# A change to a kernel

A Trainium2 kernel in raw Bass. Each change is traced through the code before it is run; then its result is given, and at the end why.

## The inputs

From the reference program:

~~~python
kernel_name = 'mk_seq_preln_d1_jaxref_r8_8492e7'
~~~

The reference program's inputs, by name, type and shape:

~~~text
L0_attn_x: float32 [2, 1024, 128]
L0_attn_h_filter: float32 [4, 128]
L0_attn_g_filter: float32 [4, 128]
L0_attn_h_synth: float32 [4, 128]
L0_attn_g_synth: float32 [4, 128]
L0_attn_norm_gamma: float32 [128]
L0_attn_norm_beta: float32 [128]
L0_ffn_gate_w: float32 [16, 128]
L0_ffn_up_w: float32 [16, 512, 128]
L0_ffn_up_b: float32 [16, 512]
L0_ffn_gw: float32 [16, 512, 128]
L0_ffn_gb: float32 [16, 512]
L0_ffn_down_w: float32 [16, 128, 512]
L0_ffn_down_b: float32 [16, 128]
L0_ffn_sh_gate_w: float32 [256, 128]
L0_ffn_sh_up_w: float32 [256, 128]
L0_ffn_sh_down_w: float32 [128, 256]
~~~

## The kernel

This version passes the check below. Parts that the changes do not touch are left out, as marked.

~~~python
from contextlib import ExitStack
import concourse.bass as bass
from concourse import mybir
ALU = mybir.AluOpType
ACT = mybir.ActivationFunctionType
AX = mybir.AxisListType
F32 = mybir.dt.float32
F16 = mybir.dt.float16
BF16 = mybir.dt.bfloat16
I32 = mybir.dt.int32
U32 = mybir.dt.uint32
U16 = mybir.dt.uint16
P = 128
# ... lines 14 to 16 left out
def wavelet_attention_moe(nc, x, packed, weights, shared, down_b, out):
    NB, SEQ, C = x.shape
    TOK = NB * SEQ
    E, _, KINDS, FT, _ = weights.shape
    SHT = shared.shape[1] // KINDS
    CAP = -(-TOK * 2 // E)
    BLK = TOK // 256
    BPB = BLK // NB
    NT = TOK // P
# ... lines 26 to 28 left out
    CH = CAP // P
    BITS = 30
    AHEAD = 11
    BETWEEN = (2, 2, 2, 2, 2, 2, 2, 2, 1, 1, 1, 1, 1, 0, 0, 0)
    LOW = 16
    HI = 16
    ROUND16 = 1.5 * 2 ** 27
    h_rows = nc.dram_tensor("h_rows", [TOK, ROW], F32)
    ctx = ExitStack()
    with ctx:
        ctx.enter_context(nc.allow_low_precision(reason="exact integers"))
        def sb(name, shape, dt=F32):
            return ctx.enter_context(nc.sbuf_tensor(name, shape, dt))
        def sem(name):
            return ctx.enter_context(nc.semaphore(name))
        bank = [ctx.enter_context(nc.psum_tensor(f"bank{i}", [P, 512], F32)) for i in range(8)]
        ident = sb("ident", [P, P])
        same8 = sb("same8", [P, P])
# ... lines 47 to 55 stand in the diff
        taps = consts[:, 0:16]
        gate_wT = consts[:, 16:32]
        biasT = consts[:, 32:160].rearrange("p (k j e) -> p k j e", k=2, j=FT)
# ... lines 59 to 67 left out
        gate_cT = sb("gate_cT", [P, E])
        x1T = sb("x1T", [P, 2, 512])
        logits = sb("logits", [P, 256])
        x_tok = sb("x_tok", [P, NT, C])
        x1 = sb("x1", [P, NT, C])
        hrow = sb("hrow", [P, NT, ROW])
        hT = sb("hT", [P, NT, P])
        wT = sb("wT", [P, E, KINDS, FT, P])
        area = sb("area", [P, 2048 + 4 * 514 + 2 * 516 + 2 * 514 * 2 + 4 * 258])
        at = [0]
        def carve(n, base=None):
            if base is not None:
                at[0] = base
            a = area[:, at[0]:at[0] + n]
            at[0] += n
            return a
        xn_tok = carve(2048, 0).rearrange("p (i c) -> p i c", i=NT)
        xp = carve(4 * 514).rearrange("p (r b n) -> p r b n", r=2, b=NB)
        l1p = carve(2 * 516).rearrange("p (b n) -> p b n", b=NB)
        h1p = carve(2 * 514).rearrange("p (b n) -> p b n", b=NB)
# ... lines 88 to 108 stand in the diff
        flat_hT = hT[:, :, :].rearrange("p i t -> p (i t)")
        flat_hrow = hrow[:, :, :].rearrange("p i t -> p (i t)")
        gath = flat_hT[:, 0:GBUF * CH * ROW].rearrange("p (s c r) -> p s c r", s=GBUF, c=CH)
# ... lines 112 to 115 left out
        junk = sb("junk", [P, 3, 256], BF16)
        sgate = sb("sgate", [P, 2, 512])
        SGB = 1024 // CAP
        sgate_e = sgate[:, :, :].rearrange("p t n -> p (t n)").rearrange("p (s n) -> p s n", n=CAP)
# ... lines 120 to 126 stand in the diff
        mean_var = sb("mean_var", [P, NT, 2])
        var_eps = sb("var_eps", [P, NT])
        rstd = sb("rstd", [P, NT])
        sum_var = sb("sum_var", [P, NT])
        shift = sb("shift", [P, NT])
        cnt = sb("cnt", [P, 8], BF16)
        neg_half8 = sb("neg_half8", [P, P], BF16)
        below = sb("below", [P, 256], BF16)
        search = sb("search", [P, 16])
        sh_hid = sb("sh_hid", [P, 2, 2, 512])
        sh_up = sb("sh_up", [P, 2, 512])
# ... lines 138 to 146 stand in the diff
        s_shw = sem("s_shw")
        s_ident = sem("s_ident")
        s_pool = sem("s_pool")
        s_masks = sem("s_masks")
# ... lines 151 to 202 left out
        s_cnt = sem("s_cnt")
        s_cand = sem("s_cand")
        s_cnta = sem("s_cnta")
        s_tot = sem("s_tot")
# ... lines 207 to 212 left out
        s_shout = sem("s_shout")
        s_base = sem("s_base")
# ... lines 215 to 229 stand in the diff
        s_xsT = sem("s_xsT")
        s_xs = sem("s_xs")
# ... lines 232 to 255 left out
        LAST = NT // 4 - 1
        def group(g):
            return slice(4 * g, 4 * g + 4)
        SUMS = [group(0), group(1), group(2), slice(NT - 4, NT - 2), slice(NT - 2, NT)]
        def psum_t(i):
            return bank[i // 4][:, (i % 4) * P:(i % 4 + 1) * P]
        def tiles(b):
            return slice(b * NT // NB, (b + 1) * NT // NB)
        ROUNDS = [b for b in range(BITS - LOW - 2, -1, -2)] + [b for b in range(LOW - 2, -1, -2)]
# ... lines 265 to 270 stand in the diff
        @block.sync
        def _(sp):
# ... lines 273 to 282 left out
            for e in range(E):
# ... lines 284 to 293 left out
            for n in range(NT // 4):
                if n < LAST - 1:
                    sp.wait_ge(s_base, n + 1)
                else:
                    sp.wait_ge(s_lastbase, n - LAST + 2)
# ... lines 299 to 301 left out
            sp.wait_ge(s_store, 16 * (NT // 4))
            sp.wait_ge(s_scat, 16 * CH * E)
        @block.gpsimd
        def _(pool):
            step = [0]
            def link(ins):
                step[0] += 1
                ins.then_inc(s_pool, 1)
                pool.wait_ge(s_pool, step[0])
            link(pool.memset(ident[:, :], 0.0))
            pool.affine_select(out=ident[:, :], in_=ident[:, :], compare_op=ALU.not_equal, fill=1.0, base=0,
                               pattern=[[-1, P]], channel_multiplier=1).then_inc(s_ident, 1)
# ... lines 314 to 323 left out
            link(pool.memset(same8[:, :], 1.0))
            link(pool.affine_select(out=same8[:, :], in_=same8[:, :], compare_op=ALU.is_ge, fill=0.0, base=0,
# ... lines 326 to 343 stand in the diff
                      allow_small_or_imprecise_dtypes=True).then_inc(s_masks, 1)
            def norm_scale(n):
# ... lines 346 to 348 left out
            def sum_scale(n):
                w = SUMS[n]
                pool.wait_ge(s_sq, n + 1)
                link(pool.tensor_scalar(sum_var[:, w], sum_var[:, w], 1.0, LN_EPS, ALU.mult, ALU.add))
# ... lines 353 to 358 stand in the diff
                last = pool.tensor_tensor(x_tok[:, i, :], x_tok[:, i, :], beta_bc, ALU.add)
            last.then_inc(s_beta, 1)
# ... lines 361 to 375 left out
            for n in range(LAST):
                for t in range(SHT):
# ... lines 378 to 381 left out
                    for k in range(0, 512, 64):
                        last = pool.tensor_tensor(sh_hid[:, n % 2, t, k:k + 64], sh_up[:, t, k:k + 64],
                                                  sgate[:, t, k:k + 64], ALU.mult)
# ... lines 385 to 403 stand in the diff
                    pool.wait_ge(s_scat, 16 * CH * e)
# ... lines 405 to 411 stand in the diff
                gather(*divmod(chunk, CH))
            chunk = AHEAD
            for e in range(E):
                scatter(e)
                for _ in range(BETWEEN[e]):
                    gather(*divmod(chunk, CH))
                    chunk += 1
        def weigh(act, e):
            act.wait_ge(s_eb, e + 1)
            for c in range(CH):
# ... lines 422 to 424 left out
        def _(act):
            def diagonals(dst, src, scales):
                for k, scale in enumerate(scales):
                    last = act.activation(dst[:, k, :], src, ACT.Copy, scale=scale)
# ... lines 429 to 438 left out
            def keep_xp(b, r):
                act.wait_ge(s_xnT, 2 * b + r + 1)
                act.copy(xp[:, r, b, 1:N1 + 1], bank[2 * b + r][:, :]).then_inc(s_xp, 1)
# ... lines 442 to 445 left out
            act.copy(gate_cT[:, :], bank[6][:, 0:E]).then_inc(s_gc, 1)
# ... lines 447 to 457 left out
            act.copy(h1p[:, 0, 1:N1 + 1], bank[4][:, :]).then_inc(s_h1a, 1)
# ... lines 459 to 463 left out
            act.copy(vT[:, :, 0:C], bank[6][:, :].rearrange("p (k c) -> p k c", k=4)).then_inc(s_vT, 1)
            act.wait_ge(s_qvT, 2)
            act.copy(kT[:, :], bank[7][:, :]).then_inc(s_kT, 1)
            diagonals(diag_c[:, 0:5, :], centre[:, :], [tap_sum(0, k) for k in range(5)])
            act.wait_ge(s_attnT, 2)
            act.copy(ap_[:, 1, 1:N2 + 1], bank[7][:, 0:N2]).then_inc(s_apa, 1)
            def keep_odd(b):
                act.wait_ge(s_up2, b + 1)
                act.copy(r1p[:, b, 2:N1 + 2:2], ODD_BANK[b][:, 0:N2]).then_inc(s_r1a, 1)
# ... lines 473 to 485 left out
            def keep_x1T(g):
                act.wait_ge(s_x1Tp, g + 1)
                act.copy(x1T[:, g % 2, :], bank[6 + g % 2][:, :]).then_inc(s_x1T, 1)
            def keep_hT(g):
                act.wait_ge(s_hTp, g + 1)
                act.copy(hT[:, group(g), :].rearrange("p i t -> p (i t)"), bank[6 + g % 2][:, :]).then_inc(s_hT, 1)
# ... lines 492 to 505 left out
            def keep_down(n):
# ... lines 507 to 509 left out
                act.copy(sh_down[:, :], bank[4][:, :]).then_inc(s_shdn, 1)
            def count_third(r):
# ... lines 512 to 514 left out
                act.activation(below[:, :], keys_of(r), ACT.Sign, bias=search[:, 4:5], scale=-1.0,
                               accum_out=cnt[:, 2:3]).then_inc(s_cnta, 1)
            def keep_shared(n, part):
                t, kind = divmod(part, 2)
                if kind:
                    act.wait_ge(s_shu, SHT * n + t + 1)
                    act.copy(sh_up[:, t, :], bank[2 + t][:, :]).then_inc(s_shupe, 1)
# ... lines 522 to 526 left out
            def keep_part(r):
                n, part = divmod(r, PERIOD)
# ... lines 529 to 532 left out
            for r in range(len(ROUNDS)):
                count_third(r)
                if r == 0:
                    act.activation(hrow[:, :, C:ROW].rearrange("p (k r) e -> p k r e", r=2),
                                   logits[:, :].rearrange("p (r e k) -> p k r e", r=2, e=E), ACT.Sigmoid).then_inc(s_hrow, 1)
# ... lines 538 to 542 left out
                if r == PERIOD:
                    features((4 * LAST, 4 * LAST + 1))
                if r == PERIOD + 1:
                    features((4 * LAST + 2,))
                if r == PERIOD + 2:
                    features((4 * LAST + 3,)).then_inc(s_hna, 1)
# ... lines 549 to 556 stand in the diff
                e, j = divmod(q, FT)
                act.wait_ge(s_gu, q + 1)
# ... lines 559 to 564 left out
            weigh(act, E - 1)
        @block.vector
        def _(dve):
            step = [0]
            def link(ins):
                step[0] += 1
                ins.then_inc(s_dve, 1)
                dve.wait_ge(s_dve, step[0])
            def row_stats(n, src):
# ... lines 574 to 578 left out
                link(last)
                for i in range(w.start, w.stop):
                    last = dve.bn_aggr(mean_var[:, i, :], stats[:, i, :])
                link(last)
                dve.tensor_scalar(var_eps[:, w], mean_var[:, w, 1], LN_EPS, None, ALU.add).then_inc(s_stats, 1)
            def norm_shift(n):
                w = norm_tiles_of(n)
                dve.wait_ge(s_rstd, n)
                dve.scalar_tensor_tensor(shift[:, w], mean_var[:, w, 0], -1.0, rstd[:, w], ALU.mult, ALU.mult).then_inc(s_shift, 1)
            def norm_tiles(those, dst, src):
                for i in those:
# ... lines 590 to 596 stand in the diff
            dve.wait_ge(s_const, 16)
            syn = taps[:, 8:16].rearrange("p (f k) -> p f k", f=2)
# ... lines 599 to 606 left out
            for b in range(NB):
                dve.wait_ge(s_xp, 2 * b + 2)
                dst = l1p[:, b, 1:N1 + 1]
                for k, (r, o) in enumerate(PHASE):
                    src = xp[:, r, b, o:o + N1]
                    if k == 0:
                        ins = dve.tensor_scalar(dst, src, taps[:, 0:1], None, ALU.mult)
                    else:
                        ins = dve.scalar_tensor_tensor(dst, src, taps[:, k:k + 1], dst, ALU.mult, ALU.add)
# ... lines 616 to 627 left out
            def high1(k):
                r, o = PHASE[k]
                dst, src = h1p[:, 1, 1:N1 + 1], xp[:, r, 1, o:o + N1]
# ... lines 631 to 647 left out
            dve.wait_ge(s_masks, 1)
# ... lines 649 to 652 left out
            dve.tensor_tensor(kvz[:, :, 0:C], kv[:, :, 0:C],
                              same8[:, :].unsqueeze(1).to_broadcast([P, NB, P]), ALU.mult).then_inc(s_kvm, 1)
# ... lines 655 to 661 left out
            for b in range(NB):
                dve.tensor_tensor(attn_tok[:, b, :, :].rearrange("p t (h d) -> p t h d", d=HEAD),
                                  nd[b][:, :, 0:C].rearrange("p t (h d) -> p t h d", d=HEAD),
                                  rden[:, b, :, :].unsqueeze(3).to_broadcast([P, N2 // P, C // HEAD, HEAD]),
                                  ALU.mult).then_inc(s_attn, 1)
# ... lines 667 to 669 left out
            def finish_even(b):
                dve.wait_ge((s_apv, s_apa)[b], 1)
                dst = r1p[:, b, 1:N1 + 1:2]
                for k, o in TAPS[0]:
                    ins = dve.scalar_tensor_tensor(dst, ap_[:, b, o:o + N2], tap_sum(0, k), dst, ALU.mult, ALU.add)
# ... lines 675 to 690 left out
            def block_out(g):
                for n in (g,) if g < LAST else (3, 4):
                    w = SUMS[n]
                    dve.wait_ge(s_sumrstd, n + 1)
                    if g == LAST:
                        dve.wait_ge(s_sq, LAST + 2)
# ... lines 697 to 719 left out
            dve.wait_ge(s_rstd, norm_no("x1", LAST))
            dve.wait_ge(s_logit, 1)
            dve.tensor_tensor(logits[:, :].rearrange("p (r e k) -> p r e k", r=2, e=E),
                              bank[4][:, 0:256].rearrange("p (r e k) -> p r e k", r=2, e=E),
                              rstd[:, :].rearrange("p (k r) -> p r k", r=2).unsqueeze(2).to_broadcast([P, 2, E, BLK]),
                              ALU.mult).then_inc(s_scaled, 1)
            norm_shift(norm_no("x1", LAST))
            low, high = halves[:, 0, :], halves[:, 1, :]
            thr, reached, cand, base, ktab, found = (search[:, a:b] for a, b in ((0, 1), (1, 2), (2, 5), (5, 8), (8, 11),
# ... lines 729 to 740 left out
            for r, bit in enumerate(ROUNDS):
                unit = 1.0 if r < ROUNDS_HIGH else 2.0 ** -LOW
                for k in range(2):
                    last = dve.tensor_scalar(junk[:, k, :], keys, cand[:, k:k + 1], 0.0, ALU.is_ge, ALU.add,
                                             accum_out=cnt[:, k:k + 1])
                last.then_inc(s_cnt, 1)
# ... lines 747 to 753 left out
                dve.wait_ge(s_tot, r + 1)
                link(dve.tensor_scalar(search[:, 11:14], bank[5][:, 509:512], float(CAP), 0.0, ALU.is_ge, ALU.add,
                                       accum_out=reached))
                if bit:
                    dve.scalar_tensor_tensor(cand, reached.to_broadcast([P, 3]), unit * (1 << bit), base, ALU.mult,
# ... lines 759 to 761 left out
                else:
                    owed = None
                    link(raise_thr(unit * (1 << bit)))
                    link(dve.tensor_scalar(found, thr, 0.5 * unit, None, ALU.add))
                    if keys is high:
                        dve.scalar_tensor_tensor(both, high, found, low1, ALU.subtract, ALU.add)
                        dve.memset(thr, 0.5 * 2.0 ** -LOW)
                        for k in range(3):
                            last = dve.memset(cand[:, k:k + 1], float((k + 1) << ROUNDS[r + 1]) * 2.0 ** -LOW + 0.5 * 2.0 ** -LOW)
# ... lines 771 to 846 stand in the diff
                    dve.wait_ge(s_scat, 16 * CH * (e - 1))
                dve.tensor_tensor(eo[:, e % 2, :, :], bank[3 + e % 2][:, 0:CAP].rearrange("p (c d) -> p c d", c=CH),
                                  down_b_bc[:, e, :].unsqueeze(1).to_broadcast([P, CH, C]), ALU.add).then_inc(s_eb, 1)
            dve.wait_ge(s_db_in, 16)
            for q in range(E * FT):
                e, j = divmod(q, FT)
                dve.wait_ge(s_sil, q + 1)
                if e >= 2:
                    dve.wait_ge(s_dn, e - 1)
                dve.scalar_tensor_tensor(hidden[:, e % 2, j, :], up_bank(q)[:, 0:CAP], biasT[:, 0, j, e:e + 1],
# ... lines 857 to 862 stand in the diff
        @block.tensor
        def _(pe):
            pe.wait_ge(s_ident, 1)
            def stay_warm(n, spare):
                for _ in range(n):
                    pe.matmul(spare[:, 0:P], ident[:, :], ident[:, :], start=True, stop=True)
            stay_warm(18, bank[7])
            pe.wait_ge(s_centre, 1)
            pe.wait_ge(s_const, 16)
            pe.matmul(bank[6][:, 0:E], centre[:, :], gate_wT, start=True, stop=True).then_inc(s_gcp, 1)
            stay_warm(8, bank[7])
            def turn_xn(b, r):
                pe.wait_ge((s_xnv, s_xna)[r], b + 1)
                for k in range(BPB):
                    last = pe.transpose(bank[2 * b + r][:, k * P:(k + 1) * P], xn_tok[:, 2 * (b * BPB + k) + r, :],
                                        ident[:, :])
# ... lines 879 to 892 left out
            def place(n, t):
                blk, par = divmod(4 * n + t, 2)
                return blk // BPB, par, (blk % BPB) * P, bank[n][:, t * P:(t + 1) * P]
            def add_xn(n):
                pe.wait_ge(s_xp, 2 * (n // 2) + 2)
                for t in range(4):
                    b, par, m0, dst = place(n, t)
                    pe.matmul(dst, xp[:, par, b, m0 + 1:m0 + 1 + P], ident[:, :], start=(t == 0), stop=False,
                              is_transpose=True, skip_group_check=True)
            def synth(n, those, band, d0):
                for t in those:
                    b, par, m0, dst = place(n, t)
# ... lines 905 to 981 left out
            def features_T(n):
                pe.wait_ge(s_hna, 1)
                if n == 0:
                    pe.wait_ge(s_x1T, LAST + 1)
# ... lines 986 to 1003 left out
            WARM_1 = 10
            WARM_I, WARM_E, WARM_S, WARM_L, WARM_C = 5, 3, 6, 3, 4
# ... lines 1006 to 1018 left out
            pe.wait_ge(s_masks, 1)
            def count(n):
# ... lines 1021 to 1024 left out
                pe.wait_ge(s_cnt, n)
                pe.matmul(bank[5][:, 509:511], same8_bf[:, :], cnt[:, 0:2], start=False, stop=True,
                          skip_group_check=True).then_inc(s_tot, 1)
            def shared_up(n, t, kind):
                if n:
                    pe.wait_ge((s_shsil, s_shupe)[kind], SHT * (n - 1) + t + 1)
                pe.wait_ge(s_hT, n + 1)
                rhs = hT[:, 4 * n:4 * n + 4, :].rearrange("p i t -> p (i t)")
                pe.matmul(bank[2 * kind + t][:, :], sh_wT[:, 2 * kind + t, :], rhs, start=True,
                          stop=True).then_inc((s_shg, s_shu)[kind], 1)
            def shared_down(n, t):
# ... lines 1036 to 1041 left out
                for k in range(SHT):
                    last = pe.matmul(bank[6 if n == LAST else 4][:, t * P:(t + 1) * P], sh_hid[:, n % 2, k, t * P:(t + 1) * P], sh_wT[:, 4 + k, :],
# ... lines 1044 to 1046 left out
            stay_warm(WARM_C, bank[7])
            pe.wait_ge(s_shw, 16)
            pe.wait_ge(s_score, 1)
            for r in range(len(ROUNDS)):
                count(r + 1)
                n, part = divmod(r, PERIOD)
                if n < LAST and part < 4:
                    shared_up(n, part // 2, part % 2)
                    if n:
                        shared_down(n - 1, part)
                if part == 4:
# ... lines 1058 to 1115 stand in the diff
                pe.wait_ge(s_hid, q + 1)
                if j == 0 and e >= 2:
                    pe.wait_ge(s_eb, e - 1)
                for c in range(CH):
                    last = pe.matmul(bank[3 + e % 2][:, c * P:(c + 1) * P], hidden[:, e % 2, j, c * P:(c + 1) * P],
                                     wT[:, e, 2, j, :], start=(j == 0 and c == 0), stop=(j == FT - 1),
                                     skip_group_check=True)
                if j == FT - 1:
                    last.then_inc(s_dn, 1)
            for q in range(E * FT):
                e, j = divmod(q, FT)
# ... lines 1127 to 1135 left out
                          stop=True).then_inc(s_gu, 1)
                if q == FT:
                    down(q - LAG)
# ... lines 1139 to 1144 stand in the diff
                down(q)
_OUTS = [((2, 1024, 128), 'float32')]
def _laid_out(inputs):
# ... lines 1148 to 1151 left out
    E, F, D = ffn("up_w").shape
    ft, sh = F // 128, ffn("sh_up_w").shape[0] // 128
    bias = [b.reshape(E, ft, 128).transpose(2, 1, 0).reshape(128, ft * E) for b in (ffn("up_b"), ffn("gb"))]
    packed = np.concatenate([attn(n).T for n in ("h_filter", "g_filter", "h_synth", "g_synth")]
                            + [ffn("gate_w").T] + bias
                            + [np.broadcast_to(attn(n), (128, D)) for n in ("norm_gamma", "norm_beta")], axis=1)
    rise = [w.reshape(E, ft, 128, D).transpose(0, 3, 1, 2) for w in (ffn("up_w"), ffn("gw"))]
    fall = ffn("down_w").reshape(E, D, ft, 128).transpose(0, 3, 2, 1)
    weights = np.stack(rise + [fall], axis=2)
# ... lines 1161 to 1181 left out
~~~

## The check

Each version is built for the chip and then run in the instruction-level simulator with its race detector on. The run must end, and the outputs must be finite and agree with the reference within bounds. A version can fail by a data race, a semaphore race, a deadlock, NaN or inf, wrong values, a read of memory that it has not written, or a refusal by the build. The simulator fills memory that was never written with NaN and refuses most reads of bytes that still belong to an earlier tile.

## Change 1, to the kernel above

~~~diff
--- before.py
+++ after.py
@@ -47,9 +47,19 @@
         same8_bf = sb("same8_bf", [P, P], BF16)
         earlier = sb("earlier", [P, P], BF16)
         pick = sb("pick", [P, 8])
-        sel_lo = sb("sel_lo", [HI, P])
+        ones = sb("ones", [P, P])
+        until = sb("until", [P, P], BF16)
+        ahead_of = sb("ahead_of", [P, P], BF16)
+        ident_b = sb("ident_b", [P, P], BF16)
+        lift = sb("lift", [P, P], BF16)
+        pick4 = sb("pick4", [P, 4])
+        part16 = sb("part16", [P, 2, 8])
+        part16q = sb("part16q", [P, 2, 8])
+        by_x8 = sb("by_x8", [P, 8])
+        by_x4 = sb("by_x4", [P, 8])
+        place8 = sb("place8", [P, 2, 8])
+        place4 = sb("place4", [P, 2, 4])
         token_no = sb("token_no", [P, 2 * P], F16)
-        ident_h = sb("ident_h", [P, P], F16)
         digit = sb("digit", [P, HI, 8], F16)
         half_pow = sb("half_pow", [P, NT])
         consts = sb("consts", [P, packed.shape[1]])
@@ -88,21 +98,25 @@
         r1p = carve(2 * 514).rearrange("p (b n) -> p b n", b=NB)
         h2p = carve(2 * 258).rearrange("p (b n) -> p b n", b=NB)
         ap_ = carve(2 * 258).rearrange("p (b n) -> p b n", b=NB)
-        one_hi = carve(2048, 0).bitcast(F16).rearrange("p (n a e) -> p n a e", a=HI, e=8)
-        one_lo = carve(2048).bitcast(F16).rearrange("p (n b e) -> p n b e", b=HI, e=8)
-        sel = carve(5 * 256).rearrange("p (k n) -> p k n", k=5)
+        hi_flat = carve(2048, 0).bitcast(F16)
+        lo_flat = carve(2048).bitcast(F16)
+        GROUPS = ((0, 4), (4, 4), (8, 8))
+        def hot(flat, g):
+            e0, n = GROUPS[g]
+            return flat[:, 256 * e0:256 * (e0 + n)].rearrange("p (i a e) -> p i a e", a=HI, e=n)
+        mask_T = carve(5 * 256)[:, 0:256].bitcast(BF16).rearrange("p (k n) -> p k n", k=2)
         carve(3 * 128)
         low1 = carve(256)
         both = carve(256)
         carve(128)
         slot_y = carve(256)
         slot_s = carve(256)
-        carve(256)
+        slot_a = carve(256)
+        carve(16)
         slot_h = carve(256).bitcast(F16).rearrange("p (k n) -> p k n", k=2)
         ext = carve(256)
         score2 = carve(256)
         halves = score2[:, :].bitcast(U16).rearrange("p (n h) -> p h n", h=2)
-        slot_f = score2.bitcast(F16).rearrange("p (k n) -> p k n", k=2)
         xselT = carve(2 * CAP, 4104).rearrange("p (s n) -> p s n", s=2)
         hidden = carve(2 * FT * CAP).rearrange("p (s j n) -> p s j n", s=2, j=FT)
         eo = carve(2 * CH * C).rearrange("p (s c d) -> p s c d", s=2, c=CH)
@@ -120,7 +134,8 @@
         UP_BANKS = [bank[i] for i in (0, 1, 2, 6, 7)]
         def up_bank(q):
             return UP_BANKS[q % len(UP_BANKS)]
-        slots = [bank[i][:, 0:256].rearrange("p (r e k) -> p r k e", r=2, k=BLK) for i in (5, 6)]
+        ranks = [v.rearrange("p (r e k) -> p r k e", r=2, k=BLK) for v in (bank[5][:, 0:256], bank[3][:, 0:256])]
+        LIFT = 4096.0
         def by_token(v):
             return v[:, :].rearrange("p (r k e) -> p r k e", r=2, k=BLK)
         stats = sb("stats", [P, NT, 6])
@@ -138,9 +153,8 @@
         sh_down = sb("sh_down", [P, 512])
         diag_c = sh_hid[:, :, :, :].rearrange("p s t n -> p (s t n)")[:, 0:10 * P].rearrange("p (k c) -> p k c", k=10)
         squares = sh_down[:, :].rearrange("p (t c) -> p t c", t=4)
-        itab = sb("itab", [P, 32])
-        itabT = sb("itabT", [HI, 256])
-        rows = sb("rows", [P, 2, CH, 8], U32)
+        itab = sb("itab", [P, HI])
+        rows = sb("rows", [P, CH, E], U32)
         s_x = [sem(f"s_x{h}") for h in range(2 * NB)]
         s_db_in = sem("s_db_in")
         s_wT = [sem(f"s_wT{e}") for e in range(E)]
@@ -215,15 +229,17 @@
         s_store = sem("s_store")
         s_lasthid = sem("s_lasthid")
         s_lastbase = sem("s_lastbase")
-        s_pos = sem("s_pos")
-        s_posT = sem("s_posT")
-        s_slots = sem("s_slots")
+        s_pick = sem("s_pick")
+        s_mask = sem("s_mask")
+        s_maskT = sem("s_maskT")
+        s_gtT = sem("s_gtT")
+        s_eqT = sem("s_eqT")
+        s_rank = sem("s_rank")
+        s_slota = sem("s_slota")
         s_beta = sem("s_beta")
         s_hot = sem("s_hot")
         s_tab = sem("s_tab")
-        s_itab = sem("s_itab")
-        s_itT = sem("s_itT")
-        s_itTe = sem("s_itTe")
+        s_spreadL = sem("s_spreadL")
         s_spread = sem("s_spread")
         s_rows = sem("s_rows")
         s_gath = [sem(f"s_gath{i}") for i in range(GBUF)]
@@ -265,6 +281,11 @@
         PERIOD = 5
         ODD_BANK = (bank[5], bank[4])
         ROUNDS_HIGH = (BITS - LOW) // 2
+        def table_of(g):
+            n = HI * GROUPS[g][1]
+            return (bank[6][0:n, 0:n], bank[7][0:n, 0:n], bank[5][0:n, 384:384 + n])[g]
+        def spread_of(g):
+            return bank[5][:, 256 + 16 * g:256 + 16 * g + CH * GROUPS[g][1]]
         def keys_of(r):
             return halves[:, 1, :] if r < ROUNDS_HIGH else both[:, :]
         block = ctx.enter_context(nc.Block())
@@ -326,18 +347,13 @@
                                     pattern=[[-8, 16], [0, 8]], channel_multiplier=1))
             link(pool.affine_select(out=same8[:, :], in_=same8[:, :], compare_op=ALU.is_ge, fill=0.0, base=7,
                                     pattern=[[8, 16], [0, 8]], channel_multiplier=-1))
-            pool.tensor_copy(ident_h[:, :], ident[:, :])
+            pool.tensor_copy(ident_b[:, :], ident[:, :])
             pool.tensor_copy(same8_bf[:, :], same8[:, :])
             pool.tensor_scalar(neg_half8[:, :], same8[:, :], -0.5, 0.0, ALU.mult, ALU.add)
             pool.memset(cnt[:, 4:6], 0.0)
             pool.memset(cnt[:, 6:7], float(P))
             pool.affine_select(out=earlier[:, :], in_=same8[:, :], compare_op=ALU.is_ge, fill=0.0, base=-1,
                                pattern=[[1, P]], channel_multiplier=-1)
-            link(pool.memset(sel_lo[:, :], 1.0))
-            link(pool.affine_select(out=sel_lo[:, :], in_=sel_lo[:, :], compare_op=ALU.is_ge, fill=0.0, base=0,
-                                    pattern=[[1, P]], channel_multiplier=-8))
-            link(pool.affine_select(out=sel_lo[:, :], in_=sel_lo[:, :], compare_op=ALU.is_ge, fill=0.0, base=7,
-                                    pattern=[[-1, P]], channel_multiplier=8))
             pool.iota(digit[:, :, :], pattern=[[-1, HI], [0, 8]], base=-1, channel_multiplier=0,
                       allow_small_or_imprecise_dtypes=True)
             pool.iota(token_no[:, :], pattern=[[1, 2], [256, BLK], [0, E]], base=0, channel_multiplier=2,
@@ -353,6 +369,38 @@
                 pool.tensor_tensor(sum_var[:, w], sum_var[:, w], half_pow[:, w], ALU.pow).then_inc(s_sumrstd, 1)
             norm_scale(norm_no("x", 0))
             norm_scale(norm_no("x", 1))
+            pool.wait_ge(s_pick, 1)
+            pool.memset(part16[:, :, :], 1.0)
+            pool.memset(part16q[:, :, :], 1.0)
+            link(pool.memset(ones[:, :], 1.0))
+            pool.tensor_tensor(pick4[:, :], pick[:, 0:4], pick[:, 4:8], ALU.add)
+            pool.affine_select(out=until[:, :], in_=ones[:, :], compare_op=ALU.is_ge, fill=0.0, base=0,
+                               pattern=[[1, P]], channel_multiplier=-1)
+            pool.affine_select(out=ahead_of[:, :], in_=ones[:, :], compare_op=ALU.is_ge, fill=0.0, base=-1,
+                               pattern=[[1, P]], channel_multiplier=-1)
+            pool.tensor_scalar(lift[:, :], ident[:, :], LIFT, 0.0, ALU.mult, ALU.add)
+            pool.affine_select(out=part16[:, :, :], in_=part16[:, :, :], compare_op=ALU.is_ge, fill=0.0, base=0,
+                               pattern=[[-64, 2], [-8, 8]], channel_multiplier=1)
+            link(pool.affine_select(out=part16q[:, :, :], in_=part16q[:, :, :], compare_op=ALU.is_ge, fill=0.0, base=0,
+                                    pattern=[[-32, 2], [-4, 8]], channel_multiplier=1))
+            pool.affine_select(out=part16[:, :, :], in_=part16[:, :, :], compare_op=ALU.is_ge, fill=0.0, base=7,
+                               pattern=[[64, 2], [8, 8]], channel_multiplier=-1)
+            pool.affine_select(out=part16q[:, :, :], in_=part16q[:, :, :], compare_op=ALU.is_ge, fill=0.0, base=3,
+                               pattern=[[32, 2], [4, 8]], channel_multiplier=-1)
+            for c in range(2):
+                pool.tensor_copy(place8[:, c, :], pick[:, :])
+                last = pool.tensor_copy(place4[:, c, :], pick4[:, :])
+            link(last)
+            pool.tensor_tensor(by_x8[:, :], part16[:, 0, :], part16[:, 1, :], ALU.add)
+            pool.tensor_tensor(by_x4[:, :], part16q[:, 0, :], part16q[:, 1, :], ALU.add)
+            pool.affine_select(out=place8[:, :, :], in_=place8[:, :, :], compare_op=ALU.is_ge, fill=0.0, base=0,
+                               pattern=[[-64, 2], [0, 8]], channel_multiplier=1)
+            link(pool.affine_select(out=place4[:, :, :], in_=place4[:, :, :], compare_op=ALU.is_ge, fill=0.0, base=0,
+                                    pattern=[[-32, 2], [0, 4]], channel_multiplier=1))
+            pool.affine_select(out=place8[:, :, :], in_=place8[:, :, :], compare_op=ALU.is_ge, fill=0.0, base=63,
+                               pattern=[[64, 2], [0, 8]], channel_multiplier=-1)
+            pool.affine_select(out=place4[:, :, :], in_=place4[:, :, :], compare_op=ALU.is_ge, fill=0.0, base=31,
+                               pattern=[[32, 2], [0, 4]], channel_multiplier=-1).then_inc(s_masks, 1)
             pool.wait_ge(s_xna, NB)
             pool.wait_ge(s_r1v, 1)
             for i in range(8, 12):
@@ -385,19 +433,17 @@
                     last.then_inc(s_shhid, 1)
                 if n:
                     shared_add(n - 1)
-            pool.wait_ge(s_itTe, 1)
-            pool.memset(cnt[:, 7:8], 0.0)
             def gather(e, c):
-                g, k = divmod(e, 8)
-                if e % 8 == 0 and c == 0:
-                    pool.wait_ge(s_rows, g + 1)
+                if c == 0:
+                    for g, (e0, _) in enumerate(GROUPS):
+                        if e == e0:
+                            pool.wait_ge(s_rows, g + 1)
                 if e >= GBUF and c == 0:
                     pool.wait_ge(s_eo, CH * (e - GBUF + 1))
                 pool.indirect_dma_start(out=gath[:, e % GBUF, c, :], out_offset=None, in_=h_rows[:, :],
-                                        in_offset=bass.IndirectOffsetOnAxis(ap=rows[:, g, c, k:k + 1], axis=0),
+                                        in_offset=bass.IndirectOffsetOnAxis(ap=rows[:, c, e:e + 1], axis=0),
                                         ).then_inc(s_gath[e % GBUF], 16)
             def scatter(e):
-                g, k = divmod(e, 8)
                 if e == 0:
                     pool.wait_ge(s_store, 16 * (NT // 4))
                 else:
@@ -405,7 +451,7 @@
                 for c in range(CH):
                     pool.wait_ge(s_eo, CH * e + c + 1)
                     pool.indirect_dma_start(out=out_rows, in_=eo[:, e % 2, c, :], in_offset=None,
-                                            out_offset=bass.IndirectOffsetOnAxis(ap=rows[:, g, c, k:k + 1], axis=0),
+                                            out_offset=bass.IndirectOffsetOnAxis(ap=rows[:, c, e:e + 1], axis=0),
                                             compute_op=ALU.add).then_inc(s_scat, 16)
             pool.wait_ge(s_hstore, 16 * NB)
             for chunk in range(AHEAD):
@@ -549,8 +595,10 @@
                 if r in (8, 12):
                     keep_hT(r // 4)
             keep_part(len(ROUNDS) - 1)
-            act.wait_ge(s_posT, 2)
-            act.copy(by_token(slot_s), slots[1]).then_inc(s_slots, 1)
+            act.wait_ge(s_maskT, 1)
+            act.copy(mask_T[:, 0, :], bank[6][:, 0:256]).then_inc(s_gtT, 1)
+            act.wait_ge(s_rank, 1)
+            act.copy(by_token(slot_a), ranks[0]).then_inc(s_slota, 1)
             for part in (0, 2):
                 keep_shared(LAST, part)
             for q in range(E * FT):
@@ -590,7 +638,7 @@
                     last = dve.tensor_scalar(dst(i), src(i), rstd[:, i:i + 1], shift[:, i:i + 1], ALU.mult, ALU.add)
                 return last
             dve.wait_ge(s_ident, 1)
-            dve.tensor_reduce(pick[:, :], ident[:, :].rearrange("p (a e) -> p e a", e=8), AX.X, ALU.add)
+            dve.tensor_reduce(pick[:, :], ident[:, :].rearrange("p (a e) -> p e a", e=8), AX.X, ALU.add).then_inc(s_pick, 1)
             dve.tensor_scalar(centre[:, :], ident[:, :], -1.0 / C, None, ALU.add).then_inc(s_centre, 1)
             tok = lambda i: x_tok[:, i, :]
             row_stats(1, tok)
@@ -771,76 +819,84 @@
                         last.then_inc(s_cand, 1)
                         dve.wait_ge(s_cand, r + 2)
                         keys = both
-            gt, eq, scan_gt, scan_eq = (sel[:, k, :] for k in range(4))
-            slot_gt, slot_eq = slot_f[:, 0, :], slot_f[:, 1, :]
-            dve.tensor_scalar(gt, both, found, 0.0, ALU.is_gt, ALU.add, accum_out=cnt[:, 0:1])
-            dve.tensor_scalar(eq, both, found, 0.0, ALU.is_equal, ALU.add,
-                              accum_out=cnt[:, 1:2]).then_inc(s_cnt, 1)
-            dve.wait_ge(s_cnt, len(ROUNDS) + 1)
-            dve.tensor_tensor_scan(scan_gt, gt, gt, 0.0, ALU.add, ALU.max)
-            link(dve.tensor_tensor_scan(scan_eq, eq, eq, 0.0, ALU.add, ALU.max))
-            dve.wait_ge(s_tot, len(ROUNDS) + 1)
-            dve.scalar_tensor_tensor(slot_gt, scan_gt, bank[5][:, 510:511], gt, ALU.add, ALU.mult)
-            dve.scalar_tensor_tensor(slot_eq, scan_eq, bank[5][:, 511:512], eq, ALU.add, ALU.mult).then_inc(s_pos, 1)
-            dve.wait_ge(s_posT, 1)
-            link(dve.tensor_scalar(by_token(slot_y), slots[0], -(HI + 1) / 2, ROUND16, ALU.add, ALU.add))
-            dve.wait_ge(s_slots, 1)
+            dve.tensor_scalar(junk[:, 0, :], both, found, 0.0, ALU.is_gt, ALU.add,
+                              accum_out=cnt[:, 0:1]).then_inc(s_mask, 1)
+            dve.tensor_scalar(junk[:, 1, :], both, found, 0.0, ALU.is_equal, ALU.add,
+                              accum_out=cnt[:, 1:2]).then_inc(s_mask, 1)
+            dve.wait_ge(s_maskT, 2)
+            dve.tensor_copy(mask_T[:, 1, :], bank[7][:, 0:256]).then_inc(s_eqT, 1)
+            dve.wait_ge(s_masks, 2)
+            dve.wait_ge(s_rank, 2)
+            dve.wait_ge(s_slota, 1)
+            link(dve.tensor_tensor(by_token(slot_s), by_token(slot_a), ranks[1], ALU.max))
+            link(dve.tensor_scalar(slot_y[:, :], slot_s[:, :], -(HI + 1) / 2, ROUND16, ALU.add, ALU.add))
             link(dve.scalar_tensor_tensor(slot_h[:, 1, :], slot_y[:, :], ROUND16, slot_s[:, :], ALU.subtract,
                                           ALU.subtract))
-            def one_hot(dst, k, g):
-                part = slot_h[:, k, :].rearrange("p (n e) -> p n e", e=8)[:, g::2, :]
-                return dve.tensor_tensor(dst[:, g::2, :, :], part.unsqueeze(2).to_broadcast([P, NT, HI, 8]),
-                                         digit[:, :, :].unsqueeze(1).to_broadcast([P, NT, HI, 8]), ALU.is_equal)
-            def times_token(g):
-                lo = one_lo[:, g::2, :, :]
-                tok_g = token_no[:, :].rearrange("p (n e) -> p n e", e=8)[:, g::2, :]
-                return dve.tensor_tensor(lo, lo, tok_g.unsqueeze(2).to_broadcast([P, NT, HI, 8]), ALU.mult)
-            def own_expert(g):
+            def slot_part(k, g, i0, i1):
+                e0, n = GROUPS[g]
+                part = slot_h[:, k, :].rearrange("p (i e) -> p i e", e=E)[:, i0:i1, e0:e0 + n]
+                return (part.unsqueeze(2).to_broadcast([P, i1 - i0, HI, n]),
+                        digit[:, :, 0:n].unsqueeze(1).to_broadcast([P, i1 - i0, HI, n]))
+            def hot_lo(g, i0, i1):
+                part, digits = slot_part(1, g, i0, i1)
+                return dve.tensor_tensor(hot(lo_flat, g)[:, i0:i1, :, :], part, digits, ALU.is_equal)
+            def times_token(g, i0, i1):
+                e0, n = GROUPS[g]
+                lo = hot(lo_flat, g)[:, i0:i1, :, :]
+                tok_g = token_no[:, :].rearrange("p (i e) -> p i e", e=E)[:, i0:i1, e0:e0 + n]
+                return dve.tensor_tensor(lo, lo, tok_g.unsqueeze(2).to_broadcast([P, i1 - i0, HI, n]), ALU.mult)
+            def hot_hi(g, i0, i1):
+                part, digits = slot_part(0, g, i0, i1)
+                return dve.tensor_tensor(hot(hi_flat, g)[:, i0:i1, :, :], part, digits,
+                                         ALU.is_equal).then_inc(s_hot, 1)
+            def lay_table(g):
+                n = GROUPS[g][1]
+                m = HI * n
+                own, by_x = ((pick4, by_x4), (pick4, by_x4), (pick, by_x8))[g]
                 dve.wait_ge(s_tab, g + 1)
-                link(dve.tensor_tensor(ext[:, 0:P].rearrange("p (b e) -> p b e", e=8),
-                                       bank[6 + g][:, 0:P].rearrange("p (b e) -> p b e", e=8),
-                                       pick[:, :].unsqueeze(1).to_broadcast([P, HI, 8]), ALU.mult))
-                dve.tensor_reduce(itab[:, g * HI:(g + 1) * HI], ext[:, 0:P].rearrange("p (b e) -> p b e", e=8), AX.X,
-                                  ALU.add).then_inc(s_itab, 1)
-            def keep_table(g):
-                dve.wait_ge(s_itT, g + 1)
-                dve.tensor_copy(itabT[:, g * P:(g + 1) * P], bank[5][0:HI, 0:P]).then_inc(s_itTe, 1)
+                link(dve.tensor_tensor(ext[0:m, 0:m].rearrange("p (b e) -> p b e", e=n),
+                                       table_of(g).rearrange("p (b e) -> p b e", e=n),
+                                       own[0:m, 0:n].unsqueeze(1).to_broadcast([m, HI, n]), ALU.mult))
+                link(dve.tensor_reduce(itab[0:m, :], ext[0:m, 0:m].rearrange("p (b e) -> p b e", e=n), AX.X, ALU.add))
+                dve.tensor_tensor(ext[0:m, P:2 * P].rearrange("p (b x) -> p b x", x=8),
+                                  itab[0:m, :].unsqueeze(2).to_broadcast([m, HI, 8]),
+                                  by_x[0:m, :].unsqueeze(1).to_broadcast([m, HI, 8]), ALU.mult).then_inc(s_spreadL, 1)
             def slot_rows(g):
+                e0, n = GROUPS[g]
                 dve.wait_ge(s_spread, g + 1)
-                link(dve.tensor_tensor(ext[:, P:2 * P].rearrange("p (g e a) -> p g e a", g=CH, e=8),
-                                       bank[5][:, P:2 * P].rearrange("p (g a e) -> p g e a", g=CH, e=8),
-                                       pick[:, :].unsqueeze(1).unsqueeze(1).to_broadcast([P, CH, 8, 8]), ALU.mult))
-                dve.tensor_reduce(rows[:, g, :, :].rearrange("p c e -> p (c e)"),
-                                  ext[:, P:2 * P].rearrange("p (m a) -> p m a", a=8), AX.X, ALU.add).then_inc(s_rows, 1)
+                dve.tensor_copy(rows[:, :, e0:e0 + n],
+                                spread_of(g).rearrange("p (c e) -> p c e", c=CH)).then_inc(s_rows, 1)
             def add_shared(n, src):
                 x1_n = x1[:, group(n), :].rearrange("p i c -> p (i c)")
                 dve.wait_ge(s_shout, n + 1)
                 dve.tensor_tensor(x1_n, src[:, :], x1_n, ALU.add).then_inc(s_lastbase, 1)
-            dve.tensor_scalar(slot_h[:, 0, :], slot_y[:, :], HI - ROUND16, -1.0 / HI, ALU.add, ALU.mult)
-            link(one_hot(one_lo, 1, 0))
-            times_token(0)
-            one_hot(one_hi, 0, 0).then_inc(s_hot, 1)
-            link(one_hot(one_lo, 1, 1))
-            own_expert(0)
-            keep_table(0)
+            link(hot_lo(0, 0, NT))
+            times_token(0, 0, NT)
+            link(dve.tensor_scalar(slot_h[:, 0, :], slot_y[:, :], HI - LIFT - ROUND16, -1.0 / HI, ALU.add, ALU.mult))
+            for half in range(2):
+                hot_hi(0, half * NT // 2, (half + 1) * NT // 2)
+            link(hot_lo(1, 0, NT))
+            lay_table(0)
             slot_rows(0)
+            times_token(1, 0, NT)
+            for half in range(2):
+                hot_hi(1, half * NT // 2, (half + 1) * NT // 2)
             for t in range(SHT):
                 dve.wait_ge(s_shsil, SHT * LAST + t + 1)
                 dve.wait_ge(s_shu, SHT * LAST + t + 1)
                 dve.tensor_tensor(sh_hid[:, LAST % 2, t, :], bank[2 + t][:, :], sgate[:, t, :], ALU.mult).then_inc(s_lasthid, 1)
             add_shared(LAST - 1, bank[4])
-            times_token(1)
-            one_hot(one_hi, 0, 1).then_inc(s_hot, 1)
+            lay_table(1)
+            slot_rows(1)
             add_shared(LAST, bank[6])
             def keep_x(e):
                 dve.wait_ge(s_xsT, e + 1)
                 if e >= 2:
                     dve.wait_ge(s_gu, FT * (e - 1))
                 dve.tensor_copy(xselT[:, e % 2, :], bank[5 if e else 3][:, 0:CAP]).then_inc(s_xs, 1)
-            own_expert(1)
-            keep_table(1)
             keep_x(0)
-            slot_rows(1)
+            LATER = {3: (hot_lo, 0), 4: (hot_lo, 1), 5: (times_token, 0), 6: (times_token, 1),
+                     7: (hot_hi, 0), 8: (hot_hi, 1)}
             def add_bias(e):
                 dve.wait_ge(s_dn, e + 1)
                 if e >= 2:
@@ -857,6 +913,15 @@
                                          sgate_e[:, q % SGB, :], ALU.add, ALU.mult).then_inc(s_hid, 1)
                 if (q == FT or j == 1 and e > 1):
                     add_bias(e - 1)
+                if q in LATER:
+                    piece, half = LATER[q]
+                    last = piece(2, half * NT // 2, (half + 1) * NT // 2)
+                    if piece is hot_lo:
+                        link(last)
+                if q == 9:
+                    lay_table(2)
+                if q == 12:
+                    slot_rows(2)
                 if j == 2 and e + 1 < E:
                     keep_x(e + 1)
             add_bias(E - 1)
@@ -1058,58 +1123,75 @@
                     stay_warm(WARM_S, bank[6 + n % 2])
                 if r in (1, 7, 11):
                     features_T(1 + r // 4)
-            pe.wait_ge(s_cnt, len(ROUNDS) + 1)
-            pe.matmul(bank[5][:, 510:511], earlier[:, :], cnt[:, 0:1], start=True, stop=True)
-            pe.matmul(bank[5][:, 511:512], same8_bf[:, :], cnt[:, 0:1], start=True, stop=False)
-            pe.matmul(bank[5][:, 511:512], earlier[:, :], cnt[:, 1:2], start=False, stop=True).then_inc(s_tot, 1)
+            for k in range(2):
+                pe.wait_ge(s_mask, k + 1)
+                for r in range(2):
+                    last = pe.matmul(bank[6 + k][:, r * P:(r + 1) * P], junk[:, k, r:256:2], ident_b[:, :],
+                                     start=True, stop=True)
+                last.then_inc(s_maskT, 1)
+            pe.wait_ge(s_masks, 2)
+            rank = (bank[5][:, 0:256], bank[3][:, 0:256])
+            both_r = lambda m: m[:, :].unsqueeze(1).to_broadcast([P, 2, P])
+            def rank_base(k, col, weights_of):
+                pe.matmul(rank[k], cnt[:, col:col + 1].to_broadcast([P, P]), both_r(weights_of),
+                          start=(col == 0), stop=False, skip_group_check=True)
+            rank_base(0, 0, earlier)
+            for k in range(2):
+                pe.wait_ge((s_gtT, s_eqT)[k], 1)
+                if k:
+                    rank_base(1, 0, same8_bf)
+                    rank_base(1, 1, earlier)
+                pe.matmul(rank[k], lift[:, :], mask_T[:, k, :], start=False, stop=False, skip_group_check=True)
+                pe.matmul(rank[k], until[:, :], mask_T[:, k, 0:P].unsqueeze(1).to_broadcast([P, 2, P]), start=False,
+                          stop=False, skip_group_check=True)
+                pe.matmul(rank[k][:, 0:P], ahead_of[:, :], mask_T[:, k, P:2 * P], start=False, stop=False,
+                          skip_group_check=True)
+                last = pe.matmul(rank[k][:, P:2 * P], until[:, :], mask_T[:, k, P:2 * P], start=False, stop=True,
+                                 skip_group_check=True)
+                last.then_inc(s_rank, 1)
             for t in range(4):
                 shared_down(LAST - 1, t)
-            pe.wait_ge(s_pos, 1)
-            for i in (5, 6):
-                for r in range(2):
-                    for k in range(2):
-                        last = pe.matmul(bank[i][:, r * P:(r + 1) * P], slot_f[:, k, r:256:2], ident_h[:, :],
-                                         start=(k == 0), stop=(k == 1))
-                last.then_inc(s_posT, 1)
-            for t in range(4):
-                shared_up(LAST, t // 2, t % 2)
+            shared_up(LAST, 0, 0)
             stay_warm(WARM_I, bank[7])
             def table(g):
-                pe.wait_ge(s_hot, g + 1)
+                m = HI * GROUPS[g][1]
                 for i in range(NT):
-                    n = 2 * i + g
-                    last = pe.matmul(bank[6 + g][:, 0:P], one_hi[:, n, :, :].rearrange("p a e -> p (a e)"),
-                                     one_lo[:, n, :, :].rearrange("p b e -> p (b e)"), start=(i == 0), stop=(i == NT - 1))
+                    if i % (NT // 2) == 0:
+                        pe.wait_ge(s_hot, 2 * g + 2 * i // NT + 1)
+                    last = pe.matmul(table_of(g), hot(hi_flat, g)[:, i, :, :].rearrange("p a e -> p (a e)"),
+                                     hot(lo_flat, g)[:, i, :, :].rearrange("p b e -> p (b e)"), start=(i == 0), stop=(i == NT - 1))
                 last.then_inc(s_tab, 1)
-            def turn_table(g):
-                pe.wait_ge(s_itab, g + 1)
-                pe.transpose(bank[5][0:HI, 0:P], itab[:, g * HI:(g + 1) * HI], ident[:, :]).then_inc(s_itT, 1)
             def spread(g):
-                pe.wait_ge(s_itTe, g + 1)
-                pe.matmul(bank[5][:, P:2 * P], sel_lo[:, :], itabT[:, g * P:(g + 1) * P], start=True,
+                m = HI * GROUPS[g][1]
+                pe.wait_ge(s_spreadL, g + 1)
+                place = (place4, place4, place8)[g]
+                pe.matmul(spread_of(g), ext[0:m, P:2 * P], place[0:m, :, :].rearrange("p c e -> p (c e)"), start=True,
                           stop=True).then_inc(s_spread, 1)
             table(0)
-            turn_table(0)
+            shared_up(LAST, 0, 1)
             spread(0)
+            shared_up(LAST, 1, 0)
+            shared_up(LAST, 1, 1)
+            table(1)
             pe.wait_ge(s_shsil, SHT * (LAST + 1))
-            stay_warm(WARM_1, bank[1])
             for t in range(4):
                 shared_down(LAST, t)
-            stay_warm(WARM_E, bank[1])
-            table(1)
-            pe.wait_ge(s_rows, 1)
-            turn_table(1)
+            spread(1)
+            stay_warm(WARM_E, bank[7])
             def turn_x(e):
                 pe.wait_ge(s_gath[e % GBUF], 16 * CH * (e // GBUF + 1))
                 if e:
                     pe.wait_ge(s_xs, e)
                 if e == 1:
                     pe.wait_ge(s_rows, 2)
+                if e == 3:
+                    pe.wait_ge(s_spreadL, 3)
+                if e == 4:
+                    pe.wait_ge(s_rows, 3)
                 for c in range(CH):
                     last = pe.transpose(bank[5 if e else 3][:, c * P:(c + 1) * P], gath[:, e % GBUF, c, 0:C], ident[:, :])
                 last.then_inc(s_xsT, 1)
             turn_x(0)
-            spread(1)
             LAG = 2
             def down(q):
                 e, j = divmod(q, FT)
@@ -1139,6 +1221,10 @@
                     down(q - 1)
                 elif q >= LAG and q != FT + 1:
                     down(q - LAG)
+                if q == 9:
+                    table(2)
+                if q == 12:
+                    spread(2)
                 if j == 2 and e + 1 < E:
                     turn_x(e + 1)
             for q in range(E * FT - LAG, E * FT):
~~~

### Trace

**Step 1. Inventory, in diff order.**
- Buffers: `sel_lo`, `ident_h` leave. `ones`, `until`, `ahead_of`, `ident_b`, `lift`, `pick4`, `part16(q)`, `by_x8/4`, `place8/4` arrive.
- Area: `one_hi/one_lo/sel` become `hi_flat`, `lo_flat`, `hot`, `mask_T`. `slot_a` and a 16-word gap are added; `slot_f` leaves.
- `ranks` lie in banks 5 and 3; `LIFT` is 4096. `itab` shrinks, `itabT` leaves, `rows` is [P,CH,E].
- Semaphores: six leave, eight arrive.
- `table_of` uses banks 6, 7, 5; `spread_of` uses bank 5 from column 256.
- Pool: new mask constants, a second `s_masks` increment, a new gather gate.
- ACT: `mask_T` half 0 and `slot_a` copies.
- DVE: masks, max of ranks, three expert groups, the third spread over q=3..12.
- PE: mask transposes, rank matmuls, split `shared_up(LAST)`, `table(2)` at q=9, `spread(2)` at q=12, waits in `turn_x`.

**Step 2. Sizes.** TOK=2048, E=16, CAP=256, CH=2, NT=16, BLK=8, LAST=3. FT comes from `weights.shape`. `turn_x(3)` runs at q=2·FT+2 and needs `s_spreadL` 3, fed by `table(2)` at q=9. FT=4 gives q=10, which fits; FT=3 would give q=8. The gap also points to FT=4: `xselT` 4104..4616, `hidden` 4616..6664, `eo` 6664..7176. `slot_h` starts at 7184, so `carve(16)` is exactly what clears `eo`. Space: about 2048 B/partition leave and about as many arrive.

**Step 3. Do the long-lived area buffers survive the experts?** `hi_flat` is 0..2048 and `lo_flat` 2048..4096, below `xselT`. `slot_h` is 7184..7440, `ext` 7440..7696, both above `eo`. `mask_T` 4096..4352 overlaps `xselT`, and `slot_s/slot_a` overlap `eo`. The mask readers finish before `s_rank` 2, which DVE awaits before `keep_x(0)`; the slot readers precede `add_bias(0)` on DVE. No collision among printed buffers.

**Step 4. Pool constants.** `pick` is awaited by `s_pick`. `part16[p,c,x]` is 1 for 64c+8x ≤ p ≤ 64c+8x+7, so `by_x8` marks (p//8)%8=x; `by_x4` marks (p//4)%8=x. `place4` keeps p in 32c..32c+31 with p%4=e. Each in-place second select stands behind a `link`: part16 behind part16q's first, place8 behind place4's first. Every Pool instruction here covers the same partition on input and output, so the warning about different Q7 cores does not bite. PE and DVE both wait `s_masks` 2.

**Step 5. Rank arithmetic.** The transpose puts `junk[q,2m+r]` at [m,(r,q)]. `earlier` gives counts of earlier blocks of the same expert. For r=0, `until`·mask0 plus `ahead_of`·mask1 counts columns ≤2m; for r=1, `until` on both counts ≤2m+1. Equal keys add `same8`·gt plus `earlier`·eq. Selected entries become 4096+rank and the max picks them. For rank 1..16, 4096+rank−8.5 rounds at ulp 16 to 4096; `slot_h[1]` is −rank, matching digits −1..−16. The constant 16−4096−ROUND16 is a multiple of 16, so `slot_h[0]` is −(a+1). Unselected entries give about +240, and surplus equals give −17 or below: neither matches. Counts to 256, 4096 and 0/1 are exact in BF16.

**Step 6. Accumulation bits.** `rank_base(0,0)` starts bank 5; `rank_base(1,0)` starts bank 3 and `(1,1)` does not (`start=(col == 0)`). The Trainium skill's PSUM page says a first matmul clears the written bits of the whole bank; no other start falls inside either group. The rhs are three-dimensional against a flat 256-column output, with equal element counts; the Trainium skill does not state a bar on it.

**Step 7. Is bank 3 free when rank 1 starts?** The last `shared_up(2,1,1)` result there is copied by ACT in `keep_part`, before ACT's `mask_T` copy. PE waits `s_gtT` before any bank 3 write. For banks 6 and 7, earlier ACT reads such as `keep_hT(3)` at r=12 precede `count_third(13)`, which the counting rounds consume before `s_mask`. Later `shared_up(LAST,1,1)` writes bank 3 after `table(0)` waited `s_hot` 1, after DVE's max read.

**Step 8. Spread.** Table output is [(a e),(b e')], masked by `own` where e'=e. `ext[p,(b,x)]`·`place` yields `rows[b·8+x, c, e]` = token at a=8c+x: a bijection over 256 slots. Both m=64 and m=128 have matching contraction partitions. `slot_rows(0)` waits `s_spread` 1 before `lay_table(1)` overwrites `ext`.

**Step 9. s_hot.** Increments 1,2 / 3,4 / 5,6; the wait `2 * g + 2 * i // NT + 1` gives 2g+1 at i=0 and 2g+2 at i=8. Each `hot_lo` is linked before `times_token`.

**Step 10. Gathers over live hT?** ROW=144, so a slot is 288 columns. Experts 0..3 touch 0..1151, while `shared_up(LAST)` reads 1536..2047. Expert 5 starts at 1440, but expert 4 already waited `s_rows` 2, behind `spread(1)`, which PE issues after all four `shared_up(LAST)`. The engine page says matmuls complete in program order. Ordered.

**Step 11. Bank 5 inside the expert loop.** `keep_x(2)` at DVE q=6 precedes `hot_hi` at 7, 8, which `table(2)` awaits. `turn_x(3)` at q=10 waits `s_spreadL` 3, after the table read. `spread(2)` at q=12 follows the e=3 up matmul; its wait on `xselT` 3 lies in left-out lines, though the operand needs `keep_x(3)`. `turn_x(4)` at q=14 waits `s_rows` 3.

**Step 12. Cycles?** DVE reaches `hot_hi` at q=8 needing only gu 9, so PE q=9 proceeds; DVE q=9 then gets `s_tab` 3. The gather of expert 8 comes after `scatter(2)` and waits `s_rows` 3, from DVE q=12, which needs gathers only up to expert 3. In the tail, DVE needs `s_shu` 8 before `lay_table(1)`, and PE issues it before `table(1)`; PE's `shared_down(LAST)` needs `s_lasthid`, issued by DVE before `lay_table(1)`. No cycle.

**Step 13. Weighing.** No certain fault appears. The riskiest new access is bank 5 shared by `table(2)`, `spread(2)` and `turn_x`; `if e == 3: pe.wait_ge(s_spreadL, 3)` and `if e == 4: pe.wait_ge(s_rows, 3)` close it. Residual risk lies in left-out lines and operand shapes. The forecast is a pass.

Verdict before the run: it passes the check (chance of passing: 82 in 100).

### Result

The version passed the check.

## Why change 1 passed

A near version failed with a data race:

~~~text
PsumBankConflict: PSUM bank conflict (core 0): DVE READ(bank7) and the earlier PE WRITE(bank7) both use PSUM bank 7, partitions 0-31, and nothing orders them: the earlier instruction is PE instruction #333 and engine DVE is only synchronized with PE instructions through #330.
Prior Instruction I-2212 :  PE Matmult out=[dt.float32@bank7_set+256:[[512, 128], [1, 256]]] in=[dt.bfloat16@earlier_set:[[128, 128], [0, 2], [1, 128]], dt.bfloat16@cnt_set+1:[[8, 128], [0, 128]]] start_tensor_calc=False stop_tensor_calc=False tile_size=(128, 128) tile_position=(0, 0) 
[cut]
~~~

From that version to this one (the hunks that bear on the fault; 5 others are left out):

~~~diff
--- before.py
+++ after.py
@@ -135,5 +135,5 @@
         def up_bank(q):
             return UP_BANKS[q % len(UP_BANKS)]
-        ranks = [v.rearrange("p (r e k) -> p r k e", r=2, k=BLK) for v in (bank[5][:, 0:256], bank[7][:, 256:512])]
+        ranks = [v.rearrange("p (r e k) -> p r k e", r=2, k=BLK) for v in (bank[5][:, 0:256], bank[3][:, 0:256])]
         LIFT = 4096.0
         def by_token(v):
@@ -1131,11 +1131,15 @@
                 last.then_inc(s_maskT, 1)
             pe.wait_ge(s_masks, 2)
-            rank = (bank[5][:, 0:256], bank[7][:, 256:512])
+            rank = (bank[5][:, 0:256], bank[3][:, 0:256])
             both_r = lambda m: m[:, :].unsqueeze(1).to_broadcast([P, 2, P])
-            for k, col, weights_of in ((0, 0, earlier), (1, 0, same8_bf), (1, 1, earlier)):
+            def rank_base(k, col, weights_of):
                 pe.matmul(rank[k], cnt[:, col:col + 1].to_broadcast([P, P]), both_r(weights_of),
                           start=(col == 0), stop=False, skip_group_check=True)
+            rank_base(0, 0, earlier)
             for k in range(2):
                 pe.wait_ge((s_gtT, s_eqT)[k], 1)
+                if k:
+                    rank_base(1, 0, same8_bf)
+                    rank_base(1, 1, earlier)
                 pe.matmul(rank[k], lift[:, :], mask_T[:, k, :], start=False, stop=False, skip_group_check=True)
                 pe.matmul(rank[k], until[:, :], mask_T[:, k, 0:P].unsqueeze(1).to_broadcast([P, 2, P]), start=False,
~~~

Rank 1 could most easily have broken. DVE's `dve.tensor_copy(mask_T[:, 1, :], bank[7][:, 0:256])` has only `s_maskT` 2 before it, so PE must keep off bank 7 until that read ends. Here rank 1 sits in `bank[3][:, 0:256]`, and both of its base matmuls are issued after the `s_eqT` wait, which that copy increments. The later `stay_warm(WARM_I, bank[7])` comes after the same wait.

The near version put rank 1 in `bank[7][:, 256:512]` and issued all three base matmuls before either wait. The message names PE #333: `earlier_set`, `cnt_set+1`, output `bank7_set+256`. That is the (1, 1, `earlier`) base. DVE was synchronized through #330, which fits the fourth mask matmul followed by the three bases. The DVE read is likely the mask copy.

Separate columns gave no protection. The message reports the conflict by bank and partitions, and the Trainium skill's PSUM page says two engines collide on one bank and quadrant even at different addresses. In bank 3 the old shared-expert result appears to be copied out by ACT before its `mask_T` copy, so the `s_gtT` wait covers it. The copy itself is printed in `keep_shared`, but the body of `keep_part` that calls it is partly left out.

The trace in hindsight. The forecast was right. Step 7 decided it for rank 1: bank 3 is written only after `s_gtT`, and again only after DVE's max read. It did not state that `s_eqT` separates DVE's bank 7 read from later PE writes there, including the warm-up. Step 13 ranked bank 5 as riskiest, while the near version failed on bank 7.

Step 2's "about 2048 B/partition leave" is false: 1856 B leave and 1840 B arrive. Step 4's rule for `by_x4` holds only for p below 64; above that `by_x4` is zero, which is harmless because groups 0 and 1 use only 64 partitions.

Steps 7, 10, 11 and 12 rest partly on left-out lines (ROW, GBUF, `keep_part`, the `xselT` wait, `shared_down`). The pass settles Step 6's operand-shape doubt for build and simulator; a chip run is not run.

To carry over. When a PSUM result moves or its matmuls are hoisted, list every other engine's reads and writes of that whole bank in the same quadrants, and check that each is ordered before the first new matmul, for example by a wait on a semaphore from that engine's last access or from a later compute instruction of that engine, even at disjoint columns.
